# Graph convolution with layer norm, edge filters, gather, scatter-add and residual

A Trainium2 kernel in raw Bass, and a series of changes to it. Each change is traced through the code, then its result is given.

The kernel first normalizes the node rows, multiplies them by `W_in`, and splits each fp32 product into three bf16 parts, which GpSimd stores to `xw_parts` in quads of up to four 128-row blocks. In this prologue PE, ACT, DVE and GpSimd pass each quad along through counting semaphores such as `s_xw`, `s_hi`, `s_rest`, `s_mid` and `s_lo`, while SP loads nodes and edges and clears four `acc` tensors. The main loop then takes 512 edges per chunk: it computes a softplus filter, fetches destination rows by one-hot matmuls or by gathers according to the flag `in_order`, multiplies, sums the edges of one source, and scatters with accumulation into `acc`. An epilogue adds the four accumulators, applies the output layers and adds the residual `x`. All ordering across engines comes from explicit semaphore waits.

## The inputs

The reference program's inputs, by name, type and shape:

~~~text
x: float32 [6250, 128]
src: int32 [200000]
dst: int32 [200000]
edge_attr_20: float32 [200000, 20]
edge_weight1: float32 [200000, 1]
L0_gnn_W_in: float32 [128, 128]
L0_gnn_W_f1: float32 [20, 128]
L0_gnn_b_f1: float32 [128]
L0_gnn_W_f2: float32 [128, 128]
L0_gnn_b_f2: float32 [128]
L0_gnn_W_o1: float32 [128, 128]
L0_gnn_b_o1: float32 [128]
L0_gnn_W_o2: float32 [128, 128]
L0_gnn_b_o2: float32 [128]
~~~

## The kernel

This version passes the check below. Parts that the changes do not touch are left out, as marked.

~~~python
from contextlib import ExitStack
import math
import concourse.bass as bass
from concourse import mybir
P = 128
T = 4
CE = P * T
LAST_PEELED = 6
UNROLL = 4
def gnn_kernel(nc, x, src, dst, edge_attr, cutoff, W_in, W_f1, b_f1, W_f2, b_f2, W_o1, b_o1, W_o2, b_o2, out):
    fp32, bf16, i32, i16 = mybir.dt.float32, mybir.dt.bfloat16, mybir.dt.int32, mybir.dt.int16
    ALU, ACT, AX = mybir.AluOpType, mybir.ActivationFunctionType, mybir.AxisListType
    N, F = x.shape
    E, RBF = edge_attr.shape
    NCH = -(-E // CE)
    TAIL = E - CE
    REPEATED = (NCH - 1) * CE - TAIL
    assert N % P == 0 or -(-N // P) % 4 == 1
    assert REPEATED % T == 0 and REPEATED // T in (0, 32, 48, 64, 96) and F == P
    G = -(-NCH // P)
    rows_of = [min(P, NCH - g * P) for g in range(G)]
    NB = -(-N // P)
    NLAST = N - (NB - 1) * P
    NQ = -(-NB // 4)
    ACC_ROWS = -(-(N + P) // (10 * P)) * 10 * P
    LN2 = math.log(2.0)
    acc = [nc.dram_tensor(f"acc{t}", (ACC_ROWS, F), fp32, kind="Internal").ap() for t in range(T)]
    xw_parts = nc.dram_tensor("xw_parts", (N, 3 * F), bf16, kind="Internal").ap()
    src_rows = nc.dram_tensor("src_rows", (NCH, CE), i16, kind="Internal").ap()
    dst_rows = nc.dram_tensor("dst_rows", (NCH, CE), i16, kind="Internal").ap()
    ctx = ExitStack()
    with ctx:
        def sb(name, shape, dt=fp32):
            return ctx.enter_context(nc.sbuf_tensor(name, shape, dt))
        def pb(name, shape, dt=fp32):
            return ctx.enter_context(nc.psum_tensor(name, shape, dt))
        def sem(name):
            return ctx.enter_context(nc.semaphore(name))
# ... lines 39 to 47 left out
        KA = T * RBF
# ... lines 49 to 60 left out
        ZB = 10
        assert ACC_ROWS // P % ZB == 0
        NZ = ACC_ROWS // P // ZB
# ... lines 64 to 69 left out
        EB = 4
        NPC = -(-NB // EB)
# ... lines 72 to 115 left out
        out_sb = shared_e[:, 0:2 * EB * F].rearrange("p (h b f) -> p h b f", h=2, b=EB)
        ps = [pb(f"ps{i}", [P, 512]) for i in range(8)]
        attrT_ps, hidden_ps = ps[0], ps[1]
        filter_ps, xg_ps, summed_ps = ps[2:4], ps[4:6], ps[6:8]
        s_xs = [sem(f"x_loaded{k}") for k in range(4)]
        s_w = sem("weights_loaded")
        s_chunks = [sem("src_loaded"), sem("dst_loaded"), sem("cutoff_loaded")]
        s_iota = sem("iota_done")
        s_const = sem("constants_ready")
        s_w1z = sem("w_f1_cleared")
        s_zero = sem("zeros_ready")
        s_accz = sem("accumulators_cleared")
        s_less = sem("src_less_spare_ready")
        s_var = sem("variance_ready")
        s_std = sem("std_ready")
        s_chain = sem("dve_chain")
        s_norm = sem("normed_ready")
        s_tr = sem("hT_in_psum")
        s_hT = sem("hT_ready")
        s_xw = sem("xw_in_psum")
        s_hi = sem("xw_hi_ready")
        s_rest = sem("xw_rest_ready")
        s_mid = sem("xw_mid_ready")
        s_lo = sem("xw_lo_ready")
        s_lo_pool = sem("xw_lo_ready_of_gpsimd")
        s_parts = [sem(f"xw_parts_stored{k}") for k in range(4)]
        s_bias = sem("bias_sums_in_psum")
        s_biasr = sem("bias_rows_ready")
        s_ch16 = sem("chunk_rows_16_ready")
        s_rows = sem("chunk_rows_stored")
        s_chf = sem("chunk_rows_float_ready")
        s_colps = sem("columns_in_psum")
        s_col = sem("columns_ready")
        s_cut = sem("repeated_edges_cut")
        s_diag = sem("diagonals_ready")
        s_bps = sem("bases_in_psum")
        s_base = sem("bases_ready")
        s_flag = sem("order_flag_ready")
        s_attr = [sem(f"attr_loaded{k}") for k in range(4)]
        s_dstb = [sem(f"dst_loaded{k}") for k in range(4)]
        s_srcb = [sem(f"src_loaded{k}") for k in range(4)]
        s_xwin = [sem(f"window_loaded{k}") for k in range(4)]
        s_gath = [sem(f"rows_gathered{k}") for k in range(4)]
# ... lines 159 to 182 left out
        s_ald = [sem(f"acc_loaded{k}") for k in range(4)]
        s_add01 = sem("acc_0_1_added")
        s_add23 = sem("acc_2_3_added")
        s_add = sem("acc_added")
        s_tp = sem("totalT_in_psum")
        s_t = sem("totalT_ready")
        s_o1 = sem("out_hidden_in_psum")
        s_so = sem("out_size_ready")
        s_eo = sem("out_exp_ready")
        s_lo1 = sem("out_log_and_relu_ready")
        s_o1s = sem("out_hidden_ready")
        s_o2 = sem("out_in_psum")
        s_o = sem("out_ready")
        s_ost = [sem("out_stored_even"), sem("out_stored_odd")]
        s_res = sem("residual_ready")
        def quad(q):
            b = range(4 * q, min(4 * q + 4, NB))
            return b, (NLAST if b[-1] == NB - 1 and NLAST < P else P)
        LOW_DVE = min(4, NQ)
        def low(q, eng, semaphore):
            blocks, last = quad(q)
            n = len(blocks)
            r = P if n > 1 else last
            eng.wait_ge(s_mid, q + 1)
            eng.tensor_tensor(parts[0:r, q % 4, 0:n, 2, :],
                              rest[0:r, q % 2, 0:n * F].rearrange("p (b f) -> p b f", f=F),
                              parts[0:r, q % 4, 0:n, 1, :], ALU.subtract).then_inc(semaphore, 1)
        def after_low(eng, q):
            if q < LOW_DVE:
                eng.wait_ge(s_lo, q + 1)
            else:
                eng.wait_ge(s_lo_pool, q + 1 - LOW_DVE)
        def piece(q):
            return range(EB * q, min(EB * q + EB, NB))
        def stores_until(q_end, h):
            return len(range(h, q_end, 2))
        x_pieces = [range(k * NB // 4, (k + 1) * NB // 4) for k in range(4)]
        parts_stored = [len(range(h, NQ, 4)) for h in range(4)]
        ndma = sum(1 for g in range(G) if min(rows_of[g], NCH - 1 - g * P) > 0) + 1
        def steps(eng, step):
            turns = max(0, (NCH - 2 - LAST_PEELED) // UNROLL)
            for i in range(-2, LAST_PEELED):
                step(i, i % 4)
            if turns:
                with eng.Fori(0, turns) as turn:
                    for j in range(UNROLL):
                        step(turn * UNROLL + (LAST_PEELED + j), (LAST_PEELED + j) % 4)
            for i in range(LAST_PEELED + turns * UNROLL, NCH + 1):
                step(i, i % 4)
        def known(c):
            return type(c) is int
        def exists(c):
            return not known(c) or 0 <= c < NCH
        def after(eng, semaphore, c, per=1):
            if not known(c) or c >= 0:
                eng.wait_ge(semaphore, c * per + per)
        def after_slot(eng, semaphores, c, slot, dmas=1):
            if not known(c) or c >= 0:
                eng.wait_ge(semaphores[slot], (c - slot) * (4 * dmas) + 16 * dmas)
        def both_orders(eng, value_of, body):
            eng.wait_ge(s_flag, 1)
            flag = value_of()
            with eng.If(flag == 1):
                body(True)
            with eng.Else():
                body(False)
        block = ctx.enter_context(nc.Block())
        @block.sync
        def _(sp):
            def load_nodes(k):
                b = x_pieces[k]
                whole = b if b[-1] < NB - 1 or NLAST == P else b[:-1]
                sp.dma_start(xs[:, whole[0]:whole[-1] + 1, :],
                             x[whole[0] * P:(whole[-1] + 1) * P, :].rearrange("(b p) f -> p b f", p=P)).then_inc(s_xs[k], 16)
                if len(whole) < len(b):
                    sp.dma_start(xs[0:NLAST, NB - 1, :], x[(NB - 1) * P:N, :]).then_inc(s_xs[k], 16)
            def load_chunks(k):
                a = (src, dst, cutoff.rearrange("e o -> (e o)"))[k]
                tile = chunk_f if k == 2 else chunk_i
                for g in range(G):
                    r = min(rows_of[g], NCH - 1 - g * P)
                    if r > 0:
                        sp.dma_start(tile[0:r, k, g, :], a[g * P * CE:(g * P + r) * CE].rearrange("(c e) -> c e", e=CE)).then_inc(s_chunks[k], 16)
                r = (NCH - 1) % P
                sp.dma_start(tile[r:r + 1, k, G - 1, :], a[TAIL:E].rearrange("(c e) -> c e", e=CE)).then_inc(s_chunks[k], 16)
            load_nodes(0)
            load_nodes(1)
            load_chunks(1)
            load_nodes(2)
            load_nodes(3)
            load_chunks(0)
            load_chunks(2)
            clears = [(t, k) for t in range(T) for k in range(NZ)]
            early = len(clears) * 3 // 5
            def clear(t, k):
                sp.dma_start(acc[t].rearrange("(k p r) f -> k p (r f)", p=P, r=ZB)[k], zeros[:, :]).then_inc(s_accz, 16)
            sp.wait_ge(s_zero, 1)
            for t, k in clears[0:early]:
                clear(t, k)
            for n, (k, a) in enumerate(((1, dst_rows), (0, src_rows))):
                sp.wait_ge(s_ch16, n + 1)
                for g in range(G):
                    sp.dma_start(a[g * P:g * P + rows_of[g], :], chunk_16[0:rows_of[g], k, g, :]).then_inc(s_rows, 16)
            for j, (t, k) in enumerate(clears[early:]):
                sp.wait_ge(s_rest, min(j + 1, NQ))
                clear(t, k)
            sp.wait_ge(s_rows, 16 * 2 * G)
            def loads(in_order):
                def step(i, m):
                    c, slot = i + 2, (m + 2) % 4
                    if exists(c):
                        after(sp, s_aTp, c - 4)
                        if known(c) and c == NCH - 1:
                            rows = edge_attr[TAIL:E, :]
                        else:
                            rows = edge_attr[bass.ds(c * CE, CE), :]
                        sp.dma_start(attr[:, slot, :], rows.rearrange("(p t) k -> p (t k)", t=T)).then_inc(s_attr[slot], 16)
                        after(sp, s_first, c - 4)
                        sp.sem_inc(s_sp_go, 1)
                        sp.dma_start(src_b[:, slot, :], src_rows[bass.ds(c, 1), :].to_broadcast([P, CE])).then_inc(s_srcb[slot], 16)
                        if in_order:
                            after(sp, s_oh, c - 4)
                            sp.dma_start(dst_b[:, slot, :], dst_rows[bass.ds(c, 1), :].to_broadcast([P, CE])).then_inc(s_dstb[slot], 16)
                    c, slot = i + 1, (m + 1) % 4
                    if in_order and exists(c):
                        base = sp.value_load(base_row[0:1, bass.ds(c, 1)], min_val=0, max_val=N - P)
                        after(sp, s_xgp, c - 4)
                        if known(c) and c == 0:
                            for h in range(4):
                                sp.wait_ge(s_parts[h], 16 * parts_stored[h])
                        sp.dma_start(xwin[:, slot, :], xw_parts[bass.ds(base, P), :]).then_inc(s_xwin[slot], 16)
                steps(sp, step)
            sp.wait_ge(s_base, 1)
            both_orders(sp, lambda: sp.value_load(in_order[0:1, 0:1], min_val=0, max_val=1), loads)
            for t in range(T):
                sp.wait_ge(s_scat[t], 16 * NCH)
            for q in range(NPC):
                b = piece(q)
                if q >= 4:
                    sp.wait_ge(s_add, q - 3)
                for t in range(T):
                    sp.dma_start(acc_sb[:, q % 4, t, 0:len(b) * F].rearrange("p (b f) -> p b f", f=F),
                                 acc[t][b[0] * P:(b[-1] + 1) * P, :].rearrange("(b p) f -> p b f", p=P)).then_inc(s_ald[q % 4], 16)
        @block.gpsimd
        def _(pool):
            nc.gpsimd.iota(column_no[:, :], [[1, P]], base=0, channel_multiplier=0,
                           allow_small_or_imprecise_dtypes=True).then_inc(s_iota, 1)
            nc.gpsimd.iota(row_no[:, :], [[0, 1]], base=0, channel_multiplier=1,
                           allow_small_or_imprecise_dtypes=True).then_inc(s_iota, 1)
            nc.gpsimd.memset(w_f1[:, :, :], 0.0).then_inc(s_w1z, 1)
            nc.gpsimd.memset(zeros[:, :], 0.0).then_inc(s_zero, 1)
            for k in (1, 0):
                pool.wait_ge(s_chunks[k], 16 * ndma)
                for g in range(G):
                    last = nc.gpsimd.tensor_copy(chunk_f[0:rows_of[g], k, g, :], chunk_i[0:rows_of[g], k, g, :])
                last.then_inc(s_chf, 1)
                for g in range(G):
                    last = nc.gpsimd.tensor_copy(chunk_16[0:rows_of[g], k, g, :].rearrange("c (t p) -> c p t", t=T),
                                                 chunk_i[0:rows_of[g], k, g, :].rearrange("c (p t) -> c p t", t=T))
                last.then_inc(s_ch16, 1)
            for q in range(NQ):
                blocks, last = quad(q)
                if q >= LOW_DVE:
                    low(q, pool, s_lo_pool)
                after_low(pool, q)
                if last == P:
                    pool.dma_start(xw_parts[4 * q * P:(4 * q + len(blocks)) * P, :].rearrange("(b p) c -> p b c", p=P),
                                   parts[:, q % 4, 0:len(blocks), :, :].rearrange("p b k f -> p b (k f)")).then_inc(s_parts[q % 4], 16)
                else:
                    pool.dma_start(xw_parts[blocks[-1] * P:N, :],
                                   parts[0:last, q % 4, 0, :, :].rearrange("p k f -> p (k f)")).then_inc(s_parts[q % 4], 16)
            pool.wait_ge(s_col, 3 * G)
            pool.wait_ge(s_const, 1)
            nc.gpsimd.tensor_scalar(src_less_spare[:, 0:NCH, :], src_col[:, 0:NCH, :], spare_row[:, 0:1], None,
                                    ALU.subtract).then_inc(s_less, 1)
            for h in range(4):
                pool.wait_ge(s_parts[h], 16 * parts_stored[h])
            pool.wait_ge(s_accz, 16 * T * NZ)
            def scatters(in_order):
                def step(i, m):
                    c, slot = i + 1, (m + 1) % 4
                    if not in_order and exists(c):
                        after(pool, s_xgp, c - 4)
                        after(pool, s_dnow, c)
                        pool.sem_inc(s_go, 1)
                        for t in range(T):
                            nc.gpsimd.indirect_dma_start(
                                out=gathered[:, slot, t, :], out_offset=None, in_=xw_parts[:, :],
                                in_offset=bass.IndirectOffsetOnAxis(ap=dst_now[:, slot, t:t + 1], axis=0)).then_inc(s_gath[slot], 16)
                    c, slot = i - 1, (m - 1) % 4
                    if exists(c):
                        after(pool, s_idx, c)
                        after(pool, s_s, c)
                        for t in range(T):
                            after(pool, s_scat[t], c - 1, 16)
                            pool.sem_inc(s_go, 1)
                            nc.gpsimd.indirect_dma_start(
                                out=acc[t], out_offset=bass.IndirectOffsetOnAxis(ap=target[:, slot, t:t + 1], axis=0),
                                in_=summed[:, slot, t * F:(t + 1) * F], in_offset=None,
                                compute_op=ALU.add).then_inc(s_scat[t], 16)
                steps(pool, step)
            both_orders(pool, lambda: pool.value_load(in_order[0:1, 0:1], min_val=0, max_val=1), scatters)
            for q in range(NPC + 4):
                if q < NPC:
                    n, h = len(piece(q)) * F, q % 4
                    pool.wait_ge(s_ald[h], 16 * T * (q // 4 + 1))
                    nc.gpsimd.tensor_tensor(acc_sb[:, h, 2, 0:n], acc_sb[:, h, 2, 0:n], acc_sb[:, h, 3, 0:n], ALU.add).then_inc(s_add23, 1)
                if q >= 4:
                    b, h = piece(q - 4), q % 2
                    pool.wait_ge(s_o, q - 3)
                    if b[-1] == NB - 1 and NLAST < P:
                        pool.dma_start(out[b[-1] * P:N, :], out_sb[0:NLAST, h, 0, :]).then_inc(s_ost[h], 16)
                    else:
                        pool.dma_start(out[b[0] * P:(b[-1] + 1) * P, :].rearrange("(b p) f -> p b f", p=P),
                                       out_sb[:, h, 0:len(b), :]).then_inc(s_ost[h], 16)
            for h in range(2):
                pool.wait_ge(s_ost[h], 16 * stores_until(NPC, h))
        @block.scalar
        def _(act):
            for tile, a in ((w_in, W_in), (w_f2, W_f2), (w_o1, W_o1), (w_o2, W_o2)):
                act.dma_start(tile[:, :], a).then_inc(s_w, 16)
            act.dma_start(bo1[:, :], b_o1.rearrange("(p o) -> p o", o=1)).then_inc(s_w, 16)
            for tile, a in ((bf2_row, b_f2), (bo2_row, b_o2)):
                act.dma_start(tile[:, :], a.rearrange("(o f) -> o f", o=1).to_broadcast([P, F])).then_inc(s_w, 16)
            act.wait_ge(s_w1z, 1)
            for t in range(T):
                act.dma_start(w_f1[t * RBF:(t + 1) * RBF, t, :], W_f1).then_inc(s_w, 16)
                act.dma_start(w_f1[KA:KA + 1, t, :], b_f1.rearrange("(o f) -> o f", o=1)).then_inc(s_w, 16)
            act.wait_ge(s_var, 1)
            nc.scalar.activation(std[:, :], std[:, :], ACT.Sqrt).then_inc(s_std, 1)
            nc.scalar.preload_act_table_set("natural_log_exp_and_others")
            def relu(q):
                blocks, last = quad(q)
                w = (len(blocks) - 1) * P + last
                act.wait_ge(s_tr, q + 1)
                if q >= 2:
                    act.wait_ge(s_xw, q - 1)
                nc.scalar.activation(hT[:, q % 2, 0:w], ps[q % 2][:, 0:w], ACT.Relu).then_inc(s_hT, 1)
            def high(q):
                blocks, last = quad(q)
                n = len(blocks)
                r = P if n > 1 else last
                act.wait_ge(s_xw, q + 1)
                if q >= 4:
                    act.wait_ge(s_parts[q % 4], 16 * (q // 4))
                nc.scalar.activation(parts[0:r, q % 4, 0:n, 0, :], ps[2 + q % 2][0:r, 0:n * F].rearrange("p (b f) -> p b f", f=F),
                                     ACT.Copy).then_inc(s_hi, 1)
            def middle(q):
                blocks, last = quad(q)
                n = len(blocks)
                r = P if n > 1 else last
                act.wait_ge(s_rest, q + 1)
                nc.scalar.activation(parts[0:r, q % 4, 0:n, 1, :], rest[0:r, q % 2, 0:n * F].rearrange("p (b f) -> p b f", f=F),
                                     ACT.Copy).then_inc(s_mid, 1)
            def column(j):
                n, g = divmod(j, G)
                r = rows_of[g]
                act.wait_ge(s_colps, j + 1)
                nc.scalar.activation((dst_col, cut_col, src_col)[n][:, g * P:g * P + r, :],
                                     ps[4 + j % 2][:, 0:T * r].rearrange("p (t c) -> p c t", t=T), ACT.Copy).then_inc(s_col, 1)
            for q in range(NQ + 2):
                if q < NQ:
# ... lines 445 to 454 left out
                def step(i, m):
                    c = i + 2
                    if exists(c):
                        after(act, s_aTp, c)
                        after(act, s_hp, c - 2)
                        nc.scalar.activation(attrT[0:KA, m % 2, :], attrT_ps[0:KA, m % 2 * P:m % 2 * P + P],
                                             ACT.Copy).then_inc(s_aT, 1)
                    c, odd = i + 1, (m + 1) % 2
                    if exists(c):
                        after(act, s_hp, c)
                        after(act, s_h, c - 2)
                        nc.scalar.activation(hidden_exp[:, odd, :], hidden_ps[:, :], ACT.Abs).then_inc(s_size, 1)
                        after(act, s_size, c)
                        nc.scalar.activation(hidden_exp[:, odd, :], hidden_exp[:, odd, :], ACT.Exp, scale=-1.0).then_inc(s_exp, 1)
                        after(act, s_exp, c)
                        nc.scalar.activation(hidden_exp[:, odd, :], hidden_exp[:, odd, :], ACT.Ln, bias=1.0).then_inc(s_log, 1)
                    c, odd = i, m % 2
                    if exists(c):
                        after(act, s_xgp, c)
                        after(act, s_msg, c - 2)
                        for t in range(T):
                            last = nc.scalar.activation(xg[:, odd, t * F:(t + 1) * F], xg_ps[odd][:, t * F:(t + 1) * F], ACT.Copy,
                                                        scale=cut_col[:, bass.ds(c, 1), t])
                        last.then_inc(s_xg, 1)
                    c, odd, slot = i - 1, (m - 1) % 2, (m - 1) % 4
                    if exists(c):
                        after(act, s_sp, c)
                        for t in range(T):
                            after(act, s_scat[t], c - 4, 16)
                        nc.scalar.activation(summed[:, slot, :], summed_ps[odd][:, :], ACT.Copy).then_inc(s_s, 1)
# ... lines 485 to 489 left out
            for q in range(NPC + 1):
                if q < NPC:
                    n, h = len(piece(q)) * P, q % 2
                    act.wait_ge(s_tp, q + 1)
                    if q >= 2:
                        act.wait_ge(s_o1, q - 1)
                    nc.scalar.activation(totalT[:, h, 0:n], ps[2 + h][:, 0:n], ACT.Copy).then_inc(s_t, 1)
                if q >= 1:
                    k, h = q - 1, (q - 1) % 2
# ... lines 499 to 510 left out
        def _(dve):
            chain = [0]
            def link(ins):
                chain[0] += 1
                ins.then_inc(s_chain, 1)
                dve.wait_ge(s_chain, chain[0])
            V = nc.vector
# ... lines 518 to 528 left out
            for k, blocks in enumerate(x_pieces):
                dve.wait_ge(s_xs[k], 32 if k == 3 and NLAST < P else 16)
                for b in blocks:
                    r = P if b < NB - 1 else NLAST
# ... lines 533 to 538 left out
            V.tensor_scalar(std[:, :], meanvar[:, :, 1], 1e-5, None, ALU.add).then_inc(s_var, 1)
            dve.wait_ge(s_w, 16 * (7 + 2 * T))
            dve.wait_ge(s_bias, 1)
            V.scalar_tensor_tensor(bo2_row[:, :], ps[4][:, F:2 * F], -LN2, bo2_row[:, :], ALU.mult, ALU.add)
            link(V.scalar_tensor_tensor(bf2_row[:, :], ps[4][:, 0:F], -LN2, bf2_row[:, :], ALU.mult, ALU.add))
            link(V.tensor_copy(bf2_hi[:, :], bf2_row[:, :]))
            link(V.tensor_tensor(bf2_rest[:, :], bf2_row[:, :], bf2_hi[:, :], ALU.subtract))
            link(V.tensor_copy(bf2_mid[:, :], bf2_rest[:, :]))
            V.tensor_scalar(bf2_sum[:, :], bf2_hi[:, :], is_row[:, 0:1], None, ALU.mult)
            link(V.tensor_tensor(bf2_rest[:, :], bf2_rest[:, :], bf2_mid[:, :], ALU.subtract))
            link(V.scalar_tensor_tensor(bf2_sum[:, :], bf2_mid[:, :], is_row[:, 1:2], bf2_sum[:, :], ALU.mult, ALU.add))
            for t in range(T):
                last = V.scalar_tensor_tensor(bf2_parts[:, t, :], bf2_rest[:, :], is_row[:, 2:3], bf2_sum[:, :], ALU.mult, ALU.add)
            last.then_inc(s_biasr, 1)
            dve.wait_ge(s_chf, 1)
            for g in range(G):
                r = rows_of[g]
                V.tensor_reduce(dst_min[0:r, g:g + 1], chunk_f[0:r, 1, g, :], AX.X, ALU.min)
                last = V.tensor_reduce(dst_max[0:r, g:g + 1], chunk_f[0:r, 1, g, :], AX.X, ALU.max)
            link(last)
            for g in range(G):
                last = V.tensor_scalar(dst_min[0:rows_of[g], g:g + 1], dst_min[0:rows_of[g], g:g + 1], float(N - P), None, ALU.min)
            link(last)
            for g in range(G):
                r = rows_of[g]
                last = V.tensor_tensor(spread[0:r, g:g + 1], dst_max[0:r, g:g + 1], dst_min[0:r, g:g + 1], ALU.subtract)
            link(last)
            for g in range(G):
                r = rows_of[g]
                V.tensor_scalar(diag[0:r, g, 0, 0:r], ident[0:r, 0:r], dst_min[0:r, g:g + 1], None, ALU.mult)
                last = V.tensor_scalar(diag[0:r, g, 1, 0:r], ident[0:r, 0:r], spread[0:r, g:g + 1], None, ALU.mult)
            last.then_inc(s_diag, 1)
            dve.wait_ge(s_std, 1)
            link(V.reciprocal(rstd[:, :], std[:, :]))
            def normalize(q):
                for b in quad(q)[0]:
                    r = P if b < NB - 1 else NLAST
                    last = V.tensor_scalar(normed[0:r, b, :], xs[0:r, b, :], meanvar[0:r, b, 0:1], rstd[0:r, b:b + 1],
                                           ALU.subtract, ALU.mult)
                last.then_inc(s_norm, 1)
            def rest_of(q):
                blocks, last = quad(q)
                n = len(blocks)
                r = P if n > 1 else last
                dve.wait_ge(s_hi, q + 1)
                if q >= 2:
                    after_low(dve, q - 2)
                V.tensor_tensor(rest[0:r, q % 2, 0:n * F].rearrange("p (b f) -> p b f", f=F),
                                ps[2 + q % 2][0:r, 0:n * F].rearrange("p (b f) -> p b f", f=F),
                                parts[0:r, q % 4, 0:n, 0, :], ALU.subtract).then_inc(s_rest, 1)
            normalize(0)
            normalize(1)
            for q in range(NQ + 2):
                if 2 <= q < LOW_DVE + 2:
                    low(q - 2, dve, s_lo)
                if q + 2 < NQ:
                    normalize(q + 2)
                if q == min(3, NQ):
                    dve.wait_ge(s_bps, 1)
                    V.tensor_scalar(window_col[:, 0:NCH], ps[6][:, 0:NCH], row_no[:, 0:1], None, ALU.add)
                    V.tensor_copy(base_row[0:1, 0:NCH], ps[6][0:1, 0:NCH]).then_inc(s_base, 1)
                    link(V.tensor_reduce(far[0:1, 0:1], ps[7][0:1, 0:NCH], AX.X, ALU.max))
                    V.tensor_scalar(in_order[0:1, 0:1], far[0:1, 0:1], float(P), None, ALU.is_lt).then_inc(s_flag, 1)
                if q < NQ:
                    rest_of(q)
            dve.wait_ge(s_col, 3 * G)
            if REPEATED:
                V.memset(cut_col[0:REPEATED // T, NCH - 1, :], 0.0).then_inc(s_cut, 1)
            dve.wait_ge(s_less, 1)
            def work(in_order):
                def step(i, m):
                    c, slot, odd = i + 1, (m + 1) % 4, (m + 1) % 2
                    if in_order and exists(c):
                        after_slot(dve, s_dstb, c, slot)
                        after(dve, s_xgp, c - 2)
                        V.tensor_scalar(onehot[:, odd, :], dst_b[:, slot, :], window_col[:, bass.ds(c, 1)], None,
                                        ALU.is_equal).then_inc(s_oh, 1)
                    if not in_order and exists(c):
                        after_slot(dve, s_gath, c - 4, slot, T)
                        V.tensor_copy(dst_now[:, slot, :], dst_col[:, bass.ds(c, 1), :].rearrange("p o t -> p (o t)")).then_inc(s_dnow, 1)
                    if exists(i + 1):
                        after(dve, s_log, i + 1)
                        after(dve, s_fp, i - 1)
                        V.scalar_tensor_tensor(hidden[:, (m + 1) % 2, :], hidden_ps[:, :], 0.0, hidden_exp[:, (m + 1) % 2, :],
                                               ALU.max, ALU.add).then_inc(s_h, 1)
                    c, slot, odd = i, m, m % 2
                    if exists(c):
                        after_slot(dve, s_srcb, c, slot)
                        after(dve, s_sp, c - 2)
                        V.tensor_tensor(same[:, odd, :].rearrange("p (t e) -> p t e", t=T),
                                        src_b[:, slot, :].rearrange("p (t e) -> p t e", t=T),
                                        src_col[:, bass.ds(c, 1), :].rearrange("p o t -> p (o t)").unsqueeze(2).to_broadcast([P, T, P]),
                                        ALU.is_equal).then_inc(s_same, 1)
                        for t in range(T):
                            last = V.scalar_tensor_tensor(same_earlier[:, odd, t * P:(t + 1) * P], src_b[:, slot, t * P:(t + 1) * P],
                                                          src_col[:, bass.ds(c, 1), t], earlier[:, :],
                                                          ALU.is_equal, ALU.mult, accum_out=n_earlier[:, slot, t:t + 1])
                        last.then_inc(s_first, 1)
                        if not in_order:
                            after_slot(dve, s_gath, c, slot, T)
                            after(dve, s_xg, c - 2)
                            g = gathered[:, slot, :, :]
                            V.tensor_tensor(two_parts, g[:, :, 0:F], g[:, :, F:2 * F], ALU.add).then_inc(s_two, 1)
                            after(dve, s_two, c)
                            V.tensor_tensor(xg_ps[odd][:, :].rearrange("p (t f) -> p t f", t=T), two_parts,
                                            g[:, :, 2 * F:3 * F], ALU.add).then_inc(s_xgp, 1)
                        after(dve, s_fp, c)
                        after(dve, s_xg, c)
                        V.tensor_tensor(message[:, odd, :], filter_ps[odd][:, :], xg[:, odd, :], ALU.mult).then_inc(s_msg, 1)
                        after(dve, s_first, c)
                        V.scalar_tensor_tensor(picked[:, slot, :], n_earlier[:, slot, :], 0.0,
                                               src_less_spare[:, bass.ds(c, 1), :].rearrange("p o t -> p (o t)"),
                                               ALU.is_equal, ALU.mult).then_inc(s_pick, 1)
                        after(dve, s_pick, c)
                        for t in range(T):
                            after(dve, s_scat[t], c - 4, 16)
                        V.tensor_scalar(target[:, slot, :], picked[:, slot, :], spare_row[:, 0:1], None,
                                        ALU.add).then_inc(s_idx, 1)
# ... lines 657 to 662 left out
            def add_up(q):
                n, h = len(piece(q)) * F, q % 4
                dve.wait_ge(s_ald[h], 16 * T * (q // 4 + 1))
                V.tensor_tensor(acc_sb[:, h, 0, 0:n], acc_sb[:, h, 0, 0:n], acc_sb[:, h, 1, 0:n], ALU.add).then_inc(s_add01, 1)
                dve.wait_ge(s_add01, q + 1)
                dve.wait_ge(s_add23, q + 1)
                if q >= 2:
                    dve.wait_ge(s_tp, q - 1)
                V.tensor_tensor(total[:, q % 2, 0:n], acc_sb[:, h, 0, 0:n], acc_sb[:, h, 2, 0:n], ALU.add).then_inc(s_add, 1)
            def out_hidden(q):
                n, h = len(piece(q)) * P, q % 2
                dve.wait_ge(s_lo1, q + 1)
                if q >= 2:
                    dve.wait_ge(s_o2, q - 1)
                V.tensor_tensor(hid_o[:, h, 0:n], relu_o[:, h, 0:n], size_o[:, h, 0:n], ALU.add).then_inc(s_o1s, 1)
            def finish(q):
                b, h = piece(q), q % 2
                r = NLAST if b[-1] == NB - 1 else P
                dve.wait_ge(s_o2, q + 1)
                if q >= 2:
                    dve.wait_ge(s_ost[h], 16 * stores_until(q - 1, h))
                V.tensor_tensor(out_sb[0:r, h, 0:len(b), :], ps[6 + h][0:r, 0:len(b) * F].rearrange("p (b f) -> p b f", f=F),
                                xs[0:r, b[0]:b[-1] + 1, :], ALU.add).then_inc(s_o, 1)
# ... lines 686 to 693 left out
        def _(pe):
            MM, TR = nc.tensor.matmul, nc.tensor.transpose
            pe.wait_ge(s_const, 1)
            def tr(q):
                blocks, last = quad(q)
                pe.wait_ge(s_norm, q + 1)
                if q >= 2:
                    pe.wait_ge(s_hT, q - 1)
                for j, b in enumerate(blocks):
                    r = last if j == len(blocks) - 1 else P
                    ins = TR(ps[q % 2][:, j * P:j * P + r], normed[0:r, b, :], ident[0:r, 0:r])
                ins.then_inc(s_tr, 1)
            def product(q):
                blocks, last = quad(q)
                pe.wait_ge(s_hT, q + 1)
                if q >= 2:
                    pe.wait_ge(s_rest, q - 1)
                for j, b in enumerate(blocks):
                    r = last if j == len(blocks) - 1 else P
                    ins = MM(ps[2 + q % 2][0:r, j * F:(j + 1) * F], hT[:, q % 2, j * P:j * P + r], w_in[:, :], start=True, stop=True)
                ins.then_inc(s_xw, 1)
            pe.wait_ge(s_w, 16 * (7 + 2 * T))
            MM(ps[4][:, 0:F], ones[:, :], w_f2[:, :], start=True, stop=True)
            MM(ps[4][:, F:2 * F], ones[:, :], w_o2[:, :], start=True, stop=True).then_inc(s_bias, 1)
            def column(j):
                n, g = divmod(j, G)
                k, r = (1, 2, 0)[n], rows_of[g]
                if k == 2:
                    pe.wait_ge(s_chunks[2], 16 * ndma)
                else:
                    pe.wait_ge(s_chf, 2 - k)
                if j == 0:
                    pe.wait_ge(s_biasr, 1)
                if j >= 2:
                    pe.wait_ge(s_col, j - 1)
                for t in range(T):
                    ins = TR(ps[4 + j % 2][:, t * r:(t + 1) * r],
                             chunk_f[0:r, k, g, :].rearrange("c (p t) -> c t p", t=T)[:, t, :], ident[0:r, 0:r])
                ins.then_inc(s_colps, 1)
            def bases():
                pe.wait_ge(s_diag, 1)
                for k in range(2):
                    for g in range(G):
                        r = rows_of[g]
                        ins = MM(ps[6 + k][:, g * P:g * P + r], ones[0:r, :], diag[0:r, g, k, 0:r], start=True, stop=True)
                ins.then_inc(s_bps, 1)
            for q in range(NQ + 1):
                if q < NQ:
                    tr(q)
                if q >= 1:
                    product(q - 1)
                    if q == 1:
                        bases()
                    if q - 1 < 3 * G:
                        column(q - 1)
            for j in range(NQ, 3 * G):
                column(j)
            def products(in_order):
                def step(i, m):
                    c, slot, odd = i + 2, (m + 2) % 4, m % 2
                    if exists(c):
                        after_slot(pe, s_attr, c, slot)
                        after(pe, s_aT, c - 1)
                        TR(attrT_ps[0:KA, odd * P:odd * P + P], attr[:, slot, :], ident[:, :]).then_inc(s_aTp, 1)
                    c, odd = i + 1, (m + 1) % 2
                    if exists(c):
                        after(pe, s_aT, c)
                        after(pe, s_h, c - 1)
                        for t in range(T):
                            ins = MM(hidden_ps[:, t * P:(t + 1) * P], w_f1[:, t, :], attrT[0:KA + 1, odd, :], start=True, stop=True)
                        ins.then_inc(s_hp, 1)
                    c, slot, odd = i, m, m % 2
                    if in_order and exists(c):
                        after(pe, s_oh, c)
                        after_slot(pe, s_xwin, c, slot)
                        after(pe, s_xg, c - 2)
                        for t in range(T):
                            for k in range(3):
                                ins = MM(xg_ps[odd][:, t * F:(t + 1) * F], onehot[:, odd, t * P:(t + 1) * P],
                                         xwin[:, slot, k * F:(k + 1) * F], start=(k == 0), stop=(k == 2))
                        ins.then_inc(s_xgp, 1)
                    if exists(c):
                        after(pe, s_h, c)
                        after(pe, s_msg, c - 2)
                        MM(filter_ps[odd][:, :], ones_bf[:, :], bf2_parts[:, :, :].rearrange("p t f -> p (t f)"),
                           start=True, stop=False, skip_group_check=True)
                        for t in range(T):
                            ins = MM(filter_ps[odd][:, t * F:(t + 1) * F], hidden[:, odd, t * P:(t + 1) * P], w_f2[:, :],
                                     start=False, stop=(t == T - 1), skip_group_check=True)
                        ins.then_inc(s_fp, 1)
                    c, odd = i - 1, (m - 1) % 2
                    if exists(c):
                        after(pe, s_same, c)
                        after(pe, s_msg, c)
                        after(pe, s_s, c - 2)
                        for t in range(T):
                            ins = MM(summed_ps[odd][:, t * F:(t + 1) * F], same[:, odd, t * P:(t + 1) * P],
                                     message[:, odd, t * F:(t + 1) * F], start=True, stop=True)
                        ins.then_inc(s_sp, 1)
                steps(pe, step)
            both_orders(pe, lambda: pe.value_load(in_order[0:1, 0:1], min_val=0, max_val=1), products)
            for q in range(NPC + 2):
# ... lines 796 to 803 left out
                if 1 <= q < NPC + 1:
# ... lines 805 to 807 left out
                    if k >= 2:
                        pe.wait_ge(s_lo1, k - 1)
                    MM(ps[4 + h][:, 0:n], w_o1[:, :], totalT[:, h, 0:n], start=True, stop=True).then_inc(s_o1, 1)
                if q >= 2:
                    k, h = q - 2, q % 2
# ... lines 813 to 818 left out
_INS = ['x', 'src', 'dst', 'edge_attr_20', 'edge_weight1', 'L0_gnn_W_in', 'L0_gnn_W_f1', 'L0_gnn_b_f1', 'L0_gnn_W_f2',
        'L0_gnn_b_f2', 'L0_gnn_W_o1', 'L0_gnn_b_o1', 'L0_gnn_W_o2', 'L0_gnn_b_o2']
def kernel(**inputs):
# ... lines 822 to 827 left out
    for name in _INS:
        a = _np.ascontiguousarray(inputs[name])
        arrays[f"in_{name}_dram"] = a
        args.append(nc.dram_tensor(f"in_{name}_dram", a.shape, _mybir.dt.from_np(a.dtype), kind="ExternalInput").ap())
    shape = arrays["in_x_dram"].shape
    args.append(nc.dram_tensor("out_dram", shape, _mybir.dt.float32, kind="ExternalOutput").ap())
# ... lines 834 to 837 left out
~~~

## The check

Each version is built for the chip and then run in the instruction-level simulator with its race detector on. The run must end, and the outputs must be finite and agree with the reference within bounds. A version can fail by a data race (a PSUM bank conflict among them), a semaphore race, a deadlock, NaN or inf, wrong values, a read of memory that it has not written, or a refusal by the build. The simulator fills memory that was never written with NaN and refuses most reads of bytes that still belong to an earlier tile.

## Change 1, to the kernel above

~~~diff
--- before.py
+++ after.py
@@ -198,20 +198,6 @@
         def quad(q):
             b = range(4 * q, min(4 * q + 4, NB))
             return b, (NLAST if b[-1] == NB - 1 and NLAST < P else P)
-        LOW_DVE = min(4, NQ)
-        def low(q, eng, semaphore):
-            blocks, last = quad(q)
-            n = len(blocks)
-            r = P if n > 1 else last
-            eng.wait_ge(s_mid, q + 1)
-            eng.tensor_tensor(parts[0:r, q % 4, 0:n, 2, :],
-                              rest[0:r, q % 2, 0:n * F].rearrange("p (b f) -> p b f", f=F),
-                              parts[0:r, q % 4, 0:n, 1, :], ALU.subtract).then_inc(semaphore, 1)
-        def after_low(eng, q):
-            if q < LOW_DVE:
-                eng.wait_ge(s_lo, q + 1)
-            else:
-                eng.wait_ge(s_lo_pool, q + 1 - LOW_DVE)
         def piece(q):
             return range(EB * q, min(EB * q + EB, NB))
         def stores_until(q_end, h):
@@ -266,14 +252,14 @@
                 r = (NCH - 1) % P
                 sp.dma_start(tile[r:r + 1, k, G - 1, :], a[TAIL:E].rearrange("(c e) -> c e", e=CE)).then_inc(s_chunks[k], 16)
             load_nodes(0)
+            load_chunks(1)
             load_nodes(1)
-            load_chunks(1)
             load_nodes(2)
             load_nodes(3)
             load_chunks(0)
             load_chunks(2)
             clears = [(t, k) for t in range(T) for k in range(NZ)]
-            early = len(clears) * 3 // 5
+            early = len(clears) // 2
             def clear(t, k):
                 sp.dma_start(acc[t].rearrange("(k p r) f -> k p (r f)", p=P, r=ZB)[k], zeros[:, :]).then_inc(s_accz, 16)
             sp.wait_ge(s_zero, 1)
@@ -284,7 +270,7 @@
                 for g in range(G):
                     sp.dma_start(a[g * P:g * P + rows_of[g], :], chunk_16[0:rows_of[g], k, g, :]).then_inc(s_rows, 16)
             for j, (t, k) in enumerate(clears[early:]):
-                sp.wait_ge(s_rest, min(j + 1, NQ))
+                sp.wait_ge(s_lo, min(j + 1, NQ))
                 clear(t, k)
             sp.wait_ge(s_rows, 16 * 2 * G)
             def loads(in_order):
@@ -342,9 +328,7 @@
                 last.then_inc(s_ch16, 1)
             for q in range(NQ):
                 blocks, last = quad(q)
-                if q >= LOW_DVE:
-                    low(q, pool, s_lo_pool)
-                after_low(pool, q)
+                pool.wait_ge(s_lo, q + 1)
                 if last == P:
                     pool.dma_start(xw_parts[4 * q * P:(4 * q + len(blocks)) * P, :].rearrange("(b p) c -> p b c", p=P),
                                    parts[:, q % 4, 0:len(blocks), :, :].rearrange("p b k f -> p b (k f)")).then_inc(s_parts[q % 4], 16)
@@ -582,15 +566,23 @@
                 r = P if n > 1 else last
                 dve.wait_ge(s_hi, q + 1)
                 if q >= 2:
-                    after_low(dve, q - 2)
+                    dve.wait_ge(s_lo, q - 1)
                 V.tensor_tensor(rest[0:r, q % 2, 0:n * F].rearrange("p (b f) -> p b f", f=F),
                                 ps[2 + q % 2][0:r, 0:n * F].rearrange("p (b f) -> p b f", f=F),
                                 parts[0:r, q % 4, 0:n, 0, :], ALU.subtract).then_inc(s_rest, 1)
+            def low(q):
+                blocks, last = quad(q)
+                n = len(blocks)
+                r = P if n > 1 else last
+                dve.wait_ge(s_mid, q + 1)
+                V.tensor_tensor(parts[0:r, q % 4, 0:n, 2, :],
+                                rest[0:r, q % 2, 0:n * F].rearrange("p (b f) -> p b f", f=F),
+                                parts[0:r, q % 4, 0:n, 1, :], ALU.subtract).then_inc(s_lo, 1)
             normalize(0)
             normalize(1)
             for q in range(NQ + 2):
-                if 2 <= q < LOW_DVE + 2:
-                    low(q - 2, dve, s_lo)
+                if q >= 2:
+                    low(q - 2)
                 if q + 2 < NQ:
                     normalize(q + 2)
                 if q == min(3, NQ):
~~~

The change gives the `low` step of every quad to the vector engine under `s_lo`, drops the GpSimd share, swaps two input loads, and issues half the clears early and the rest behind `s_lo`. Two things are to be checked: whether each `low(q - 2)` is issued before `rest_of(q)` waits for it and overwrites `rest`, and whether the sync engine's waits on `s_lo` depend on nothing it issues later.

Turn `q` of the DVE loop `for q in range(NQ + 2)` issues `low(q - 2)`, then `normalize(q + 2)`, then `rest_of(q)`, so `low(0)` to `low(NQ - 1)` all occur. At `dve.wait_ge(s_lo, q - 1)`, `low(0)` to `low(q - 2)` stand ahead on the same queue, which is `q - 1` increments. `low(q - 2)` waits for `s_mid` at `q - 1`, raised by `middle(q - 2)` from the data `rest_of(q - 2)` wrote two turns earlier. Both readers of `rest[:, q % 2]`, `middle(q - 2)` and `low(q - 2)`, are thus finished before the overwrite.

`s_lo` ends at `NQ`, the largest count that SP and the GpSimd stores await. It rests on `s_rest`, `s_mid` and `s_hi`, and from quad 4 on `s_parts`, raised by the store of quad `q - 4`, which needs an earlier `s_lo` and, ahead of it on GpSimd, the chunk loads. SP feeds that chain through `s_xs` and `s_chunks`; all those loads precede the clears, and the swapped two keep their own semaphores. GpSimd awaits `s_accz` only after its store loop, so no clear waits for anything behind it.

Verdict: it passes the check.

Result: the version passed the check.

## Change 2, to the kernel above

~~~diff
--- before.py
+++ after.py
@@ -582,7 +582,7 @@
                 r = P if n > 1 else last
                 dve.wait_ge(s_hi, q + 1)
                 if q >= 2:
-                    after_low(dve, q - 2)
+                    dve.wait_ge(s_lo, q - 1)
                 V.tensor_tensor(rest[0:r, q % 2, 0:n * F].rearrange("p (b f) -> p b f", f=F),
                                 ps[2 + q % 2][0:r, 0:n * F].rearrange("p (b f) -> p b f", f=F),
                                 parts[0:r, q % 4, 0:n, 0, :], ALU.subtract).then_inc(s_rest, 1)
~~~

The change makes `rest_of` wait for `s_lo` to reach `q - 1` in place of calling `after_low(dve, q - 2)`. Two things are to be checked: whether `s_lo` reaches `q - 1` for every quad that `rest_of` handles, and whether `rest[:, q % 2]` is overwritten only after the `low(q - 2)` that reads it, on either engine, has finished.

DVE calls `low(q - 2, dve, s_lo)` only under `if 2 <= q < LOW_DVE + 2:`. `LOW_DVE` is at most 4, so turns 2 to 5 issue `low(0)` to `low(3)` and `s_lo` stops at 4. From quad 4 on, GpSimd calls `low(q, pool, s_lo_pool)`, which raises the other semaphore. The new wait asks `s_lo` for 1, 2, 3 and 4 in `rest_of(2)` to `rest_of(5)`, each met by a `low` issued just before. `rest_of(6)` asks for 5, and no instruction adds a fifth. It exists once `NQ` is 7 or more, that is for `N` above 3072.

`rest[:, 0]` is read for quad 4 by GpSimd's `low(4)`, which reports on `s_lo_pool`. The wait in `rest_of(6)` does not look there, so the end of that read cannot release DVE.

DVE stands still with `s_rest` at 6. ACT's `middle(6)` waits for 7, as does any SP clear that has come to that count, and GpSimd's `low(6)` waits for `s_mid` at 7. None of them raises `s_lo`, so the kernel deadlocks.

Verdict: it deadlocks.

Result: the version deadlocked.

~~~text
DeadlockException: Deadlock detected!
simulate(): machine quiescent with 12 timeline(s) still parked — deadlock:
  The program has branches, so an instruction said to be still to come may never run.
  Core 0: DVE is stuck at I-3243 (TensorTensor, kernel.py:586): xw_lo_ready (Sem124) is 4 and must be >= 5. Everything found on this core that adds to it has run; DVE I-3229 (TensorTensor, kernel.py:207) is the last in program order.
  Core 0: SP is stuck at I-108 (DMACopy, kernel.py:278): xw_rest_ready (Sem122) is 6 and must be >= 7. DVE I-3243 (TensorTensor, kernel.py:586) would add 1, but DVE is stuck at it; 6 more instructions would add to it.
[cut]
~~~

## Change 3, on top of change 1

This one passes the check and is taken as given; later changes start from it.

~~~diff
--- before.py
+++ after.py
@@ -137,7 +137,6 @@
         s_rest = sem("xw_rest_ready")
         s_mid = sem("xw_mid_ready")
         s_lo = sem("xw_lo_ready")
-        s_lo_pool = sem("xw_lo_ready_of_gpsimd")
         s_parts = [sem(f"xw_parts_stored{k}") for k in range(4)]
         s_bias = sem("bias_sums_in_psum")
         s_biasr = sem("bias_rows_ready")
~~~

## Change 4, on top of change 3

~~~diff
--- before.py
+++ after.py
@@ -258,7 +258,7 @@
             load_chunks(0)
             load_chunks(2)
             clears = [(t, k) for t in range(T) for k in range(NZ)]
-            early = len(clears) // 2
+            early = len(clears) * 3 // 5
             def clear(t, k):
                 sp.dma_start(acc[t].rearrange("(k p r) f -> k p (r f)", p=P, r=ZB)[k], zeros[:, :]).then_inc(s_accz, 16)
             sp.wait_ge(s_zero, 1)
@@ -269,7 +269,7 @@
                 for g in range(G):
                     sp.dma_start(a[g * P:g * P + rows_of[g], :], chunk_16[0:rows_of[g], k, g, :]).then_inc(s_rows, 16)
             for j, (t, k) in enumerate(clears[early:]):
-                sp.wait_ge(s_lo, min(j + 1, NQ))
+                sp.wait_ge(s_rest, min(j + 1, NQ))
                 clear(t, k)
             sp.wait_ge(s_rows, 16 * 2 * G)
             def loads(in_order):
~~~

The change issues three fifths of the accumulator clears early in place of half, and makes the remaining clears wait on `s_rest` in place of `s_lo`. Two things are to be checked: whether `s_rest` reaches each awaited count, up to `NQ`, without anything the sync engine issues later, and whether every slice of `acc` is still cleared once so that `s_accz` reaches `16 * T * NZ`.

`rest_of(q)` raises `s_rest` once for each `q` from 0 to `NQ - 1`, so its last count equals the cap in `min(j + 1, NQ)`. It waits for `s_hi` at `q + 1` and `s_lo` at `q - 1`; the needed `low` calls stand ahead of it on DVE. `high(q)` needs `s_xw` and, from quad 4, the `s_parts` increment of the store of quad `q - 4`, which GpSimd issues after an earlier `s_lo`. SP's contributions to this chain are the node and chunk loads, all issued before the first clear. GpSimd reaches `s_accz` only after its store loop, so the chain never comes back to a clear.

`clears` lists `T * NZ`, or 4 · `NZ`, pairs. Each `clear` zeroes 1280 rows, and `NZ` of them cover the `ACC_ROWS` rows of one `acc[t]`. `clears[0:early]` and `clears[early:]` split the list at one index, so every pair is issued once and `s_accz` gains 16 · 4 · `NZ`. `pool.wait_ge(s_accz, 16 * T * NZ)` precedes every scatter, and nothing else touches `acc` earlier, so the changed pacing exposes no bytes.

Verdict: it passes the check.

Result: the version passed the check.
